# A change to a kernel

A Trainium2 kernel in raw Bass. Each change is traced through the code before it is run; then its result is given, and at the end why.

## The inputs

From the reference program:

~~~python
kernel_name = 'mk_pixart_seq_d2_seqx_r8_0aa68d'
~~~

The reference program's inputs, by name, type and shape:

~~~text
x: float32 [2, 512, 128]
cond_1024: float32 [2, 128]
ctx_1024: float32 [2, 77, 128]
L0_xcond_ln_gamma: float32 [128]
L0_xcond_ln_beta: float32 [128]
L0_xcond_Wq: float32 [128, 128]
L0_xcond_Wk: float32 [128, 128]
L0_xcond_Wv: float32 [128, 128]
L0_xcond_router_W: float32 [384, 3]
L0_xcond_router_b: float32 [3]
L0_xcond_e_w1: float32 [3, 384, 256]
L0_xcond_e_b1: float32 [3, 256]
L0_xcond_e_w2: float32 [3, 256, 128]
L0_xcond_e_b2: float32 [3, 128]
L0_xcond_gate_w1: float32 [384, 128]
L0_xcond_gate_b1: float32 [128]
L0_xcond_gate_w2: float32 [128, 128]
L0_xcond_gate_b2: float32 [128]
L0_xcond_out_w: float32 [128, 128]
L0_xcond_out_b: float32 [128]
L1_xcond_ada_w: float32 [128, 768]
L1_xcond_ada_b: float32 [768]
L1_xcond_qkv_w: float32 [128, 384]
L1_xcond_qkv_b: float32 [384]
L1_xcond_self_o_w: float32 [128, 128]
L1_xcond_self_o_b: float32 [128]
L1_xcond_norm2_g: float32 [128]
L1_xcond_norm2_b: float32 [128]
L1_xcond_q_w: float32 [128, 128]
L1_xcond_q_b: float32 [128]
L1_xcond_kv_w: float32 [128, 256]
L1_xcond_kv_b: float32 [256]
L1_xcond_cross_o_w: float32 [128, 128]
L1_xcond_cross_o_b: float32 [128]
L1_xcond_mlp_w1: float32 [128, 512]
L1_xcond_mlp_b1: float32 [512]
L1_xcond_mlp_w2: float32 [512, 128]
L1_xcond_mlp_b2: float32 [128]
~~~

## The kernel

This version passes the check below. Parts that the changes do not touch are left out, as marked.

~~~python
import concourse.bass as bass
from concourse import mybir
from contextlib import ExitStack
B, T, C, L = 2, 512, 128, 77
P = 128
NT = T // P
NEXP = 3
RH = 2 * C
HC = NEXP * RH // P + 1
NH = 16
D = C // NH
NTU = NT // 2
TU = NTU * P
NU = B * NT // NTU
HG = 8
NG = NH // HG
# ... lines 17 to 20 left out
VW = NH * VS + 32 - VS
NPART = 3
MROW = NPART * NPART * D
KS = 96
LP = 96
LN_EPS = (1e-5, 1e-6, 1e-6, 1e-6)
UNITS = 4
COLS = ["cond0", "cond1", "ln_gamma", "ln_beta", "e_b1_0", "e_b1_1", "e_b1_2", "e_b1_3", "e_b1_4", "e_b1_5",
        "gate_b1", "shift_msa", "scale_msa", "shift_mlp", "scale_mlp", "qkv_q", "qkv_k", "qkv_v", "norm2_g",
        "norm2_b", "q_b", "kv_k", "kv_v", "mlp_b1_0", "mlp_b1_1", "mlp_b1_2", "mlp_b1_3", "e_b2_0", "e_b2_1",
        "e_b2_2"]
# ... lines 32 to 41 left out
    at, found = 0, {}
# ... lines 43 to 46 left out
def mixed_expert_attention_kernel(nc, d_x, d_w, d_rows, d_router_b, d_ident, d_ident16, d_pad, d_out):
    F32, BF16 = mybir.dt.float32, mybir.dt.bfloat16
    ALU, ACT, AX = mybir.AluOpType, mybir.ActivationFunctionType, mybir.AxisListType.X
    with ExitStack() as ctx:
        def sb(name, shape, dt=F32):
            return ctx.enter_context(nc.sbuf_tensor(name, shape, dt))
# ... lines 53 to 57 left out
        router_b = sb("router_b", [P, NEXP])
# ... lines 59 to 61 left out
        at = [0]
# ... lines 63 to 67 left out
        hidden = carve(HC * T).rearrange("p (c n) -> p c n", c=HC)
# ... lines 69 to 71 left out
        def w(pack, name):
            a, z = spans(pack)[0][name]
            return w_hidden[:, a:z] if pack == "w_hidden" else w_tiles[pack][:, a:z]
        def col(name):
            return w("w_early", "cols")[:, COLS.index(name):COLS.index(name) + 1]
        def row(name):
            return rows[:, ROWS.index(name), :]
        ctxT = w("w_early", "ctxT")
        router_w = w("w_early", "router").rearrange("p (k e) -> p k e", k=3)
# ... lines 81 to 86 left out
        def hidden_w(c, k):
            if c == HC - 1:
                return gate_w1[:, k, :]
            return e_w1[:, c // 2, k, (c % 2) * P:(c % 2 + 1) * P]
        kT0 = sb("kT0", [P, B * L])
        score_w = sb("score_w", [P, B, L + NEXP])
        v0 = sb("v0", [LP, B, C])
        hidden_b = sb("hidden_b", [P, HC, B])
        router_bc = sb("router_bc", [P, B, NEXP])
        e_out_b = sb("e_out_b", [P, NEXP, C])
        e_out_w = sb("e_out_w", [P, NEXP * RH // P, C])
        silu_cond = sb("silu_cond", [P, B])
        ada_cols = sb("ada_cols", [P, 4, B])
        gates = sb("gates", [P, B, 2, C])
        o_bias = sb("o_bias", [P, 2, C])
# ... lines 102 to 105 left out
        stats = sb("stats", [P, B, NT, 6])
# ... lines 107 to 111 left out
        nT = [sb(f"nT{b}", [P, T]) for b in range(B)]
        red0 = sb("red0", [P, B, 3, NT])
        router_x = sb("router_x", [P, B, NT, NEXP])
        route = sb("route", [P, B, NT, NEXP])
        attn0T = [sb(f"attn0T{b}", [LP, T]) for b in range(B)]
        gate = sb("gate", [P, NT, C])
# ... lines 118 to 125 stand in the diff
        k_parts = sb("k_parts", [P, NPART, T], BF16)
        kcf = sb("kcf", [P, B * L])
# ... lines 128 to 136 left out
        Vc = [sb(f"Vc{b}", [LP, VW]) for b in range(B)]
# ... lines 138 to 147 left out
        k_scr = nc.dram_tensor("k_scr", (B, NPART, P, T), BF16, kind="Internal").ap()
        kc_scr = nc.dram_tensor("kc_scr", (NPART, P, B * L), BF16, kind="Internal").ap()
        ps = ctx.enter_context(nc.psum_tensor("ps", [P, 8, T], F32))
        MAX0, EXP0, PVB, MISC = 0, 2, 6, 7
        early_in, x_in, const_in, hidden_in, out_in, rows_in, attn_in, mlp_in, pad_in = (
            sem(n) for n in ("early_in", "x_in", "const_in", "hidden_in", "out_in", "rows_in", "attn_in", "mlp_in",
                             "pad_in"))
# ... lines 155 to 164 left out
        hid_raw, hid_ready, g2_raw, g2_sum, g2_tanh, e2_raw, e2_read, e_bias, x1_ready = (
            sem(n) for n in ("hid_raw", "hid_ready", "g2_raw", "g2_sum", "g2_tanh", "e2_raw", "e2_read", "e_bias",
                             "x1_ready"))
        q_raw, k_raw, v_raw, qf_ready, kf_ready, v_ready, q_hi, k_hi, q_split, k_split, kc_split = (
            sem(n) for n in ("q_raw", "k_raw", "v_raw", "qf_ready", "kf_ready", "v_ready", "q_hi", "k_hi",
                             "q_split", "k_split", "kc_split"))
        q_out, k_out, kc_out, kc_in = (sem(n) for n in ("q_out", "k_out", "kc_out", "kc_in"))
        q_in = [sem(f"q_in{i}") for i in range(2 * NU)]
        k_in = [sem(f"k_in{i}") for i in range(B * NG)]
# ... lines 174 to 178 left out
        hT_raw, hT_ready, o_raw, x_ready, xb_ready = (
# ... lines 180 to 194 stand in the diff
            return u * NTU // NT, slice(u * NTU % NT, u * NTU % NT + NTU)
        LAG = 2
        LEAD = 24
        GROUP_MAX = HG * NTU
        MAX_PER_TILE = GROUP_MAX // NT
        def plan():
            stages, tiles, groups = [], [], []
            due = {}
# ... lines 203 to 211 left out
            def more_maxima(n):
                nonlocal maxima
                for _ in range(n):
                    if maxima == GROUP_MAX * NU * NG:
                        break
                    stages.append(("max", maxima))
                    maxima += 1
                    if maxima % GROUP_MAX == 0:
                        split_maxima(("self",) + divmod(maxima // GROUP_MAX - 1, NG))
# ... lines 221 to 247 left out
            def close_slot():
                nonlocal slot
                for stage in sorted(due.pop(slot, []), key=lambda x: x[0] != "max_T"):
                    if stage[0] == "max_split":
                        split_maxima(stage[1])
                    else:
# ... lines 254 to 276 stand in the diff
                if crossing and crossing[0][0] <= slot and (left[0][3] == 0 if left else len(tiles) - weighed <= 1):
                    u = crossing.pop(0)[1]
# ... lines 279 to 304 left out
        STAGES, TILES, GROUPS = plan()
# ... lines 306 to 313 stand in the diff
        NORM_TURN.update({stage[1]: B + i for stage, i in turns("norm_T").items()})
        PROJECT_TURN = {stage[1]: i for stage, i in turns("project").items()}
        MLP_UP_TURN = turns("mlp_up")
        UP_BANK = [(MISC, MAX0)] * (NU // 2) + [(MAX0, MAX0 + 1)] * (NU // 2)
        MLP_TURN = {stage[1]: i for stage, i in turns("mlp_down").items()}
        BIAS_TURN = {(stage[0], stage[1]): i for stage, i in turns("project", "mlp_down").items()}
        def max_place(i):
            group, rest = divmod(i, GROUP_MAX)
# ... lines 322 to 330 left out
        def _(sp):
            sp.dma_start(w_tiles["w_early"][:, :], d_w["w_early"]).then_inc(early_in, 16)
# ... lines 333 to 338 left out
            sp.dma_start(w_tiles["w_out"][:, :], d_w["w_out"]).then_inc(out_in, 16)
            sp.dma_start(rows[:, :, :], d_rows.partition_broadcast(P)).then_inc(rows_in, 16)
            sp.dma_start(w_tiles["w_attn"][:, :], d_w["w_attn"]).then_inc(attn_in, 16)
# ... lines 342 to 351 left out
            def q_rows(u, n):
                for i in range(NPART):
                    sp.dma_start(Qs[u][NPART * D * i:NPART * D * (i + 1), :, :].rearrange("p h n -> p (h n)"),
                                 q_scr[n, i].rearrange("(d h) n -> d (h n)", d=D).unsqueeze(0)
                                 .to_broadcast([NPART, D, NH * TU])).then_inc(q_in[n], 16)
            def k_rows(b, g):
                for i in range(NPART):
                    sp.dma_start(Ks[b][NPART * D * i:NPART * D * (i + 1), g * HG:(g + 1) * HG, :]
                                 .rearrange("p h n -> p (h n)"),
                                 k_scr[b].rearrange("j (d h) n -> (j d) h n", d=D)[:, g * HG:(g + 1) * HG, :]
# ... lines 362 to 378 stand in the diff
                sp.dma_start(q_scr[NU + u].rearrange("i p n -> p i n"), q_parts[:, :, 0:TU]).then_inc(q_out, 16)
                sp.wait_ge(exp_raw, 2 * (last_tile(("self", u, NG - 1)) + 1))
                sp.wait_ge(q_out, 16 * Q_WRITES[("query", u)])
                q_rows(u, NU + u)
            sp.wait_ge(kc_split, 1)
            sp.dma_start(kc_scr.rearrange("i p n -> p i n"), kc_parts[:, :, :]).then_inc(kc_out, 16)
            sp.wait_ge(kc_out, 16)
            for i in range(NPART):
# ... lines 387 to 393 stand in the diff
                elif stage == "mlp_down":
                    b, tiles = unit_tiles(n)
                    sp.wait_ge(y_ready, MLP_TURN[n] + 1)
                    sp.dma_start(d_out[b].rearrange("(p t) c -> p t c", t=NT)[:, tiles, :],
                                 x_sb[:, b, tiles, :]).then_inc(out_done, 16)
            sp.wait_ge(out_done, 16 * NU)
        @block.gpsimd
        def _(pool):
            count = [0]
            def own(ins):
                count[0] += 1
                ins.then_inc(pool_own, 1)
                pool.wait_ge(pool_own, count[0])
            def tell(ins, signal, n):
                ins.then_inc(signal, 1)
                pool.wait_ge(signal, n)
# ... lines 410 to 434 left out
            def fold_gates(b):
                pool.wait_ge(con_sb, made("o_bias"))
                pool.wait_ge(mlp_in, 16)
                own(nc.gpsimd.tensor_tensor(self_o[:, b, :], w("w_attn", "self_o"), gates[:, b, 0, :], ALU.mult))
                own(nc.gpsimd.tensor_tensor(self_ob[:, b, :], o_bias[:, 0, :], gates[:, b, 0, :], ALU.mult))
                own(nc.gpsimd.tensor_tensor(mlp_w2g[:, b, :, :], mlp_w2,
# ... lines 441 to 453 stand in the diff
                    pool.wait_ge(x1_ready, b + 1)
                    bias = self_ob[:, b, :]
                elif kind == "cross":
                    pool.wait_ge(x_ready, PROJECT_TURN[("self", u)] + 1)
                    bias = o_bias[:, 1, :]
                else:
                    pool.wait_ge(x_ready, PROJECT_TURN[("cross", u)] + 1)
                    bias = mlp_b2g[:, b, :]
                turn = BIAS_TURN[(stage, u if kind == "mlp" else (kind, u))]
                tell(nc.gpsimd.tensor_tensor(x_bias[:, b, tiles, :], x_sb[:, b, tiles, :],
                                             bias.unsqueeze(1).to_broadcast([P, NTU, C]), ALU.add), xb_ready, turn + 1)
# ... lines 465 to 475 stand in the diff
                    add_bias(stage, "mlp", n)
        @block.scalar
        def _(act):
# ... lines 479 to 508 left out
            def hidden_layer(b, c):
                if c == 0:
                    act.wait_ge(con_sb, made("hidden_b"))
                    if b:
                        act.wait_ge(e2_raw, NT * b)
                act.wait_ge(hid_raw, HC * b + c + 1)
                nc.scalar.activation(hidden[:, c, :], ps[:, EXP0 + c % 4, :], ACT.Silu,
                                     bias=hidden_b[:, c, b:b + 1]).then_inc(hid_ready, 1)
# ... lines 517 to 534 stand in the diff
                    V[b][:, :, 0:NH * VS].rearrange("p t (h s) -> p t h s", s=VS)[:, :, :, 0:D],
                    ps[:, QKV_BANK[b][2], :].rearrange("p (t h d) -> p t h d", t=NT, d=D), ACT.Copy).then_inc(v_ready, 1)
            def maximum_rows(kind, u, g):
                n = SPLIT_TURN[("max_split", (kind, u, g))]
                h0, nh = (g * HG, HG) if kind == "self" else (0, NH)
                act.wait_ge(mT_raw, n + 1)
                if n >= 2:
                    act.wait_ge(m_in[n % 2], 16 * (n // 2))
                nc.scalar.activation(max_rows[0:NPART * nh, n % 2, :],
                                     ps[0:NPART * nh, MISC, :].bitcast(BF16)[:, 0:TU], ACT.Copy).then_inc(mT_ready, 1)
                act.wait_ge(mT_ready, n + 1)
                act.dma_start(Qs[u][MROW:MROW + NPART, h0:h0 + nh, :],
                              max_rows[0:NPART * nh, n % 2, :]).then_inc(m_in[n % 2], 16)
# ... lines 548 to 568 left out
            def gelu(u, j):
                act.wait_ge(m1_raw, MLP_UP_TURN[("mlp_up", (u, j))] + 1)
                for i in range(2):
                    c = 2 * j + i
                    nc.scalar.activation(mlp_h[u][:, c, :], ps[:, UP_BANK[u][j], i * TU:(i + 1) * TU],
                                         ACT.Gelu_apprx_tanh, bias=col(f"mlp_b1_{c}")).then_inc(m1_ready, 1)
            for stage, n in STAGES:
                if stage == "hidden":
                    hidden_layer(*n)
                elif stage == "gate":
# ... lines 579 to 586 stand in the diff
                    if n == (0, 0):
                        act.wait_ge(e2_raw, NT * B)
                    exps(*n)
                elif stage == "keep":
                    keep_values(*n)
# ... lines 592 to 598 stand in the diff
        def _(dve):
            count = [0]
            def own(ins):
                count[0] += 1
                ins.then_inc(vec_own, 1)
                dve.wait_ge(vec_own, count[0])
            def tell(ins, signal, n):
                ins.then_inc(signal, 1)
                dve.wait_ge(signal, n)
# ... lines 608 to 619 left out
            def norm_apply(k, n):
                b, tiles = norm_tiles(k, n)
                turn = NORM_TURN[(k, n)]
                dve.wait_ge(rstd_ready, turn + 1)
                before = [v for (k_, n_), v in NORM_TURN.items() if v < turn and norm_tiles(k_, n_)[0] == b]
                if before:
                    dve.wait_ge(nT_raw, max(before) + 1)
                for t in range(NT)[tiles]:
                    last = nc.vector.tensor_scalar(normed[b][:, t, :], x_sb[:, b, t, :], mean_var[:, b, t, 0:1],
                                                   rstd[:, b, t:t + 1], ALU.subtract, ALU.mult)
                last.then_inc(normed_ready, 1)
            def keep(name, *steps):
                dve.wait_ge(con_raw, made(name))
                for step in steps[:-1]:
                    own(step())
                tell(steps[-1](), con_sb, made(name))
            def grid(bank, a, n, p=P):
                return ps[0:p, bank, 0:a * n].rearrange("p (a n) -> p a n", a=a)
            def bank_of(name, a, n, p=P):
                return grid(con_bank(name), a, n, p)
# ... lines 640 to 645 left out
            own(nc.vector.memset(zero16[:, :], 0.0))
# ... lines 647 to 657 stand in the diff
                nc.vector.memset(V[b][:, :, :], 1.0).then_inc(ones_set, 1)
# ... lines 659 to 666 left out
            def first_softmax_norm(b):
# ... lines 668 to 670 left out
                tell(nc.vector.tensor_tensor(attn0[b][:, :, 0:L], attn0[b][:, :, 0:L],
                                             red0[:, b, 2, :].unsqueeze(2).to_broadcast([P, NT, L]), ALU.mult),
# ... lines 673 to 699 stand in the diff
                tell(nc.vector.tensor_tensor(
# ... lines 701 to 707 left out
            for b in range(B):
                r = route[:, b, :, :]
                dve.wait_ge(rt_exp, b + 1)
                own(nc.vector.tensor_reduce(red0[:, b, 1, :], r, axis=AX, op=ALU.add))
# ... lines 712 to 724 stand in the diff
                                                        rows[:, gate0:gate0 + 2, :], ALU.add) for b in range(B)])
                keep("o_bias", lambda: nc.vector.tensor_tensor(o_bias[:, :, :], bank_of("o_bias", 2, C), rows[:, o0:o0 + 2, :],
                                                               ALU.add))
                keep("kTc", lambda: nc.vector.tensor_scalar(kcf[:, :], ps[:, con_bank("kTc"), 0:B * L], col("kv_k"),
                                                            None, ALU.add))
                keep("Vc", *[
                    lambda b=b: nc.vector.tensor_copy(
                        Vc[b][0:L, 0:NH * VS].rearrange("p (h s) -> p h s", s=VS)[:, :, 0:D],
                        ps[0:L, con_bank("Vc"), b * C:(b + 1) * C].rearrange("p (h d) -> p h d", d=D)) for b in range(B)])
                own(nc.vector.tensor_copy(kc_parts[:, 0, :], kcf[:, :]))
                own(nc.vector.tensor_tensor(kc_rest[:, :], kcf[:, :], kc_parts[:, 0, :], ALU.subtract))
                own(nc.vector.tensor_copy(kc_parts[:, 1, :], kc_rest[:, :]))
                tell(nc.vector.tensor_tensor(kc_parts[:, 2, :], kc_rest[:, :], kc_parts[:, 1, :], ALU.subtract),
                     kc_split, 1)
            def gate_sum(b):
                dve.wait_ge(g2_raw, b + 1)
                if b:
                    dve.wait_ge(x1_ready, b)
# ... lines 743 to 783 stand in the diff
                dve.wait_ge(max_raw, turn + 1)
                nc.vector.tensor_reduce(neg_max[:, b, t, h:h + 1], ps[:, MAX0 + turn % 2, :], axis=AX, op=ALU.max,
                                        negate=True).then_inc(max_read, 1)
            def cross_maxima(u, i):
                b, tiles = unit_tiles(u)
                turn = MAX_TURN[("cross_max", (u, i))]
                dve.wait_ge(max_raw, turn + 1)
# ... lines 791 to 828 left out
            def output(u):
# ... lines 830 to 833 left out
                tell(nc.vector.tensor_tensor(x_sb[:, b, tiles, :], grid(MISC, NTU, C), x_bias[:, b, tiles, :],
# ... lines 835 to 855 stand in the diff
                    split_maxima(*n)
                elif stage == "values_T":
                    normalize_values(*n)
# ... lines 859 to 866 stand in the diff
                    output(n)
        @block.tensor
# ... lines 869 to 878 stand in the diff
                return nc.tensor.matmul(out, lhsT, rhs, start=start, stop=stop)
            def product(name, emit):
                bank = con_bank(name)
                claim(bank)
                emit(bank).then_inc(con_raw, 1)
                read_by(bank, con_sb, made(name))
# ... lines 885 to 906 left out
            pe.wait_ge(con_sb, made("score_w"))
            for b in range(B):
                pe.wait_ge(nT_ready, b + 1)
                claim(SIDE[b])
                for t in range(NT):
                    last = mm(ps[:, SIDE[b], t * P:t * P + L + NEXP], nT[b][:, tiles_of(t)], score_w[:, b, :])
# ... lines 913 to 924 stand in the diff
            def chunk_products(bank, n, lhsT, rhs):
                for i in range(n):
                    last = mm(ps[:, bank, i * C:(i + 1) * C], lhsT(i), rhs(i))
                return last
            def hidden_layer(b, c):
# ... lines 930 to 932 left out
                mm(ps[:, bank, :], hidden_w(c, 1), evT[b], start=False).then_inc(hid_raw, 1)
                read_by(bank, hid_ready, HC * b + c + 1)
            for b in range(B):
                pe.wait_ge(s0_norm, b + 1)
                claim(SIDE[b])
                for t in range(NT):
# ... lines 939 to 958 stand in the diff
                for t in range(NT):
# ... lines 960 to 962 left out
            def gate_output(b):
                pe.wait_ge(hid_ready, HC * (b + 1))
                claim(PVB)
                for t in range(NT):
                    last = mm(ps[:, PVB, tiles_of(t)], hidden[:, HC - 1, tiles_of(t)], w("w_out", "gate_w2"))
                last.then_inc(g2_raw, 1)
                read_by(PVB, g2_sum, b + 1)
            def expert_output(b, t):
                pe.wait_ge(con_sb, made("e_out_w1"))
                bank = OUT_BANK[b][t]
                claim(bank)
                for e in range(NEXP):
                    for k in range(2):
                        last = mm(ps[:, bank, e * C:(e + 1) * C], hidden[:, 2 * e + k, tiles_of(t)],
# ... lines 977 to 997 stand in the diff
                    for j, k in enumerate(ADA_COLS):
# ... lines 999 to 1004 stand in the diff
                                                              lambda i: w("w_attn", ("self_o", "cross_o")[i])))
                product("kTc", lambda bank: mm(ps[:, bank, 0:B * L], w("w_attn", "kv_k"), ctxT))
                product("Vc", lambda bank: per_sequence(bank, w("w_attn", "kv_v")))
# ... lines 1008 to 1115 left out
                mm(ps[:, MISC, 0:TU], w("w_attn", "q_w"), nT[b][:, tiles.start * P:tiles.stop * P]).then_inc(q_raw, 1)
# ... lines 1117 to 1138 left out
                read_by(MISC, y_ready, MLP_TURN[u] + 1)
            for stage, n in STAGES:
# ... lines 1141 to 1155 stand in the diff
                    self_max_scores(n)
# ... lines 1157 to 1207 left out
    parts = {
        "cols": np.stack([columns[n] for n in COLS], axis=1),
        "ctxT": a["ctx_1024"].transpose(2, 0, 1).reshape(C, B * L),
        "WqT": l0["Wq"].T, "Wk": l0["Wk"], "Wv": l0["Wv"], "router": rows_first(l0["router_W"], 3),
        "gate_w1": rows_first(l0["gate_w1"], 3),
        "e_w1": l0["e_w1"].reshape(NEXP, 3, P, RH).transpose(2, 0, 1, 3).reshape(P, -1),
# ... lines 1214 to 1237 left out
~~~

## The check

Each version is built for the chip and then run in the instruction-level simulator with its race detector on. The run must end, and the outputs must be finite and agree with the reference within bounds. A version can fail by a data race, a semaphore race, a deadlock, NaN or inf, wrong values, a read of memory that it has not written, or a refusal by the build. The simulator fills memory that was never written with NaN and refuses most reads of bytes that still belong to an earlier tile. The race detector takes semaphore waits and drains, with what follows from them, as order. Queue order serves between TensorE's matmuls and transposes, except in the row-tile case below; on another engine it does not order a compute instruction's write after an earlier compute instruction's read, whatever the distance. It also counts as data races, when nothing orders them, two engines on one PSUM bank and 32-partition quadrant, reads included; two matmuls from different row tiles of one tiling mode into one bank and quadrant; and two Pool instructions in which different Q7 cores both read or both write the same 16 partitions, the cores being counted from each operand's start partition. A wait on an engine's compute instruction covers its earlier compute instructions. Most reads of SBUF or PSUM bytes last written under another tensor's name are refused, padding included.

## Change 1, to the kernel above

~~~diff
--- before.py
+++ after.py
@@ -118,8 +118,6 @@
         routed = sb("routed", [P, NT, C])
         pool_tmp = sb("pool_tmp", [P, NT, C])
         x_bias = sb("x_bias", [P, B, NT, C])
-        qf = sb("qf", [P, T])
-        kf = sb("kf", [P, T])
         q_rest = sb("q_rest", [P, T])
         k_rest = sb("k_rest", [P, T])
         q_parts = sb("q_parts", [P, NPART, T], BF16)
@@ -180,15 +178,15 @@
             sem(n) for n in ("hT_raw", "hT_ready", "o_raw", "x_ready", "xb_ready"))
         m1_raw, m1_ready, m2_raw, y_ready, out_done = (
             sem(n) for n in ("m1_raw", "m1_ready", "m2_raw", "y_ready", "out_done"))
-        CON = ["kT0", "score_w", "v0", "hidden_b", "e_out_b", "e_out_w0", "e_out_w1", "ada", "gates", "o_bias",
-               "kTc", "Vc"]
+        CON = ["kT0", "score_w", "v0", "hidden_b", "router_b", "e_out_b", "e_out_w0", "e_out_w1", "ada", "gates",
+               "o_bias", "kTc", "Vc"]
         def made(name):
             return CON.index(name) + 1
         def con_bank(name):
             return MAX0 + CON.index(name) % 2
         SIDE = (MISC, PVB)
         OUT_BANK = [[MAX0 + t % 2 for t in range(NT)], [EXP0 + t for t in range(NT)]]
-        QKV_BANK = [(PVB, MISC, MAX0), (PVB, MISC, PVB)]
+        QKV_BANK = [(PVB, MISC, MAX0), (MISC, MISC, MISC)]
         def spread(column):
             return column.to_broadcast([P, P])
         def unit_tiles(u):
@@ -254,23 +252,26 @@
                         stages.append(stage)
                 slot += 1
             stages.extend(("hidden", (0, c)) for c in range(4))
-            stages.append(("weights", 0))
+            stages += [("weights", 0), ("weights", 1)]
             stages.extend(("hidden", (0, c)) for c in range(4, HC))
             stages.append(("gate", 0))
             stages.extend(("expert", (0, t)) for t in range(NT))
             stages += [("gated", 0), ("stats", (1, 0))]
             stages.extend(("hidden", (1, c)) for c in range(4))
-            stages += [("apply", (1, 0)), ("norm_T", (1, 0)), ("hidden", (1, 4)), ("qkv", 0), ("split", 0)]
+            stages += [("apply", (1, 0)), ("norm_T", (1, 0)), ("hidden", (1, 4)), ("keys", 0), ("queries", 0), ("values", 0),
+                       ("weights", 2)]
             stages.extend(("hidden", (1, c)) for c in range(5, HC))
             stages.append(("gate", 1))
             stages.extend(("expert", (1, t)) for t in range(NT))
-            stages += [("gated", 1), ("stats", (1, 1))]
-            more_maxima(3)
+            stages.append(("gated", 1))
+            more_maxima(GROUP_MAX)
+            stages.append(("stats", (1, 1)))
+            stages.extend(due.pop(1))
+            more_maxima(4)
             stages += [("apply", (1, 1)), ("norm_T", (1, 1))]
-            more_maxima(GROUP_MAX - 3)
-            stages += [("qkv", 1), ("split", 1)]
-            stages.extend(due.pop(1))
-            more_maxima(LEAD - GROUP_MAX)
+            more_maxima(LEAD - GROUP_MAX - 4)
+            for at, stage in ((1, "keys"), (3, "queries"), (5, "values")):
+                due.setdefault(at, []).append((stage, 1))
             left = [("self", u, g, kt) for u in range(NU) for g in range(NG) for kt in range(NT)]
             weighed = 0
             while left or due or crossing or weighed < len(tiles):
@@ -306,8 +307,8 @@
         def turns(*kinds):
             return {stage: i for i, stage in enumerate(x for x in STAGES if x[0] in kinds)}
         MAX_TURN = turns("max", "cross_max")
-        B_SPLITS = turns("split", "query")
-        Q_WRITES = {stage: sum(2 if x[0] == "split" else 1 for x in list(B_SPLITS)[:i + 1])
+        B_SPLITS = turns("queries", "query")
+        Q_WRITES = {stage: sum(2 if x[0] == "queries" else 1 for x in list(B_SPLITS)[:i + 1])
                     for stage, i in B_SPLITS.items()}
         SPLIT_TURN = turns("max_split")
         NORM_TURN = {(k, b): b for k, b in ((0, 0), (0, 1))}
@@ -362,17 +363,17 @@
                                  .rearrange("a h n -> a (h n)")).then_inc(k_in[NG * b + g], 16)
             def restack_self(b):
                 units = (2 * b, 2 * b + 1)
-                sp.wait_ge(q_split, B_SPLITS[("split", b)] + 1)
+                sp.wait_ge(k_split, b + 1)
+                sp.dma_start(k_scr[b].rearrange("i p n -> p i n"), k_parts[:, :, :]).then_inc(k_out, 16)
+                sp.wait_ge(q_split, B_SPLITS[("queries", b)] + 1)
                 for u in units:
                     sp.dma_start(q_scr[u].rearrange("i p n -> p i n"),
                                  q_parts[:, :, u % 2 * TU:(u % 2 + 1) * TU]).then_inc(q_out, 16)
-                sp.wait_ge(k_split, b + 1)
-                sp.dma_start(k_scr[b].rearrange("i p n -> p i n"), k_parts[:, :, :]).then_inc(k_out, 16)
-                sp.wait_ge(q_out, 16 * Q_WRITES[("split", b)])
+                sp.wait_ge(k_out, 16 * (b + 1))
+                k_rows(b, 0)
+                sp.wait_ge(q_out, 16 * Q_WRITES[("queries", b)])
                 q_rows(units[0], units[0])
-                sp.wait_ge(k_out, 16 * (b + 1))
-                for g in range(NG):
-                    k_rows(b, g)
+                k_rows(b, 1)
                 q_rows(units[1], units[1])
             def restack_cross(u):
                 sp.wait_ge(q_split, B_SPLITS[("query", u)] + 1)
@@ -387,7 +388,7 @@
                 sp.dma_start(Kc[NPART * D * i:NPART * D * (i + 1), :, :, 0:L].rearrange("p h b n -> p (h b) n"),
                              kc_scr.rearrange("j (d h) (b n) -> (j d) (h b) n", d=D, b=B)).then_inc(kc_in, 16)
             for stage, n in STAGES:
-                if stage == "split":
+                if stage == "queries":
                     restack_self(n)
                 elif stage == "query":
                     restack_cross(n)
@@ -441,13 +442,6 @@
                                             gates[:, b, 1, :].unsqueeze(1).to_broadcast([P, MC, C]), ALU.mult))
                 tell(nc.gpsimd.tensor_tensor(mlp_b2g[:, b, :], row("mlp_b2"), gates[:, b, 1, :], ALU.mult),
                      folded, b + 1)
-            def split_k(b):
-                pool.wait_ge(kf_ready, b + 1)
-                pool.wait_ge(k_hi, b + 1)
-                own(nc.gpsimd.tensor_tensor(k_rest[:, :], kf[:, :], k_parts[:, 0, :], ALU.subtract))
-                own(nc.gpsimd.tensor_tensor(k_parts[:, 1, :], kf[:, :], k_parts[:, 0, :], ALU.subtract))
-                tell(nc.gpsimd.tensor_tensor(k_parts[:, 2, :], k_rest[:, :], k_parts[:, 1, :], ALU.subtract),
-                     k_split, b + 1)
             def add_bias(stage, kind, u):
                 b, tiles = unit_tiles(u)
                 if kind == "self":
@@ -465,11 +459,9 @@
             for stage, n in STAGES:
                 if stage == "stats":
                     inverse_deviation(*n)
-                elif stage == "split":
-                    split_k(n)
-                    if n == 0:
-                        fold_gates(0)
-                        fold_gates(1)
+                elif stage == "weights" and n == 2:
+                    fold_gates(0)
+                    fold_gates(1)
                 elif stage == "project":
                     add_bias(stage, *n)
                 elif stage == "mlp_down":
@@ -517,18 +509,20 @@
             def gate_tanh(b):
                 act.wait_ge(g2_sum, b + 1)
                 nc.scalar.activation(gate[:, :, :], gate[:, :, :], ACT.Tanh, scale=0.5).then_inc(g2_tanh, 1)
-            def high_part_q(stage, width):
+            def high_part_q(stage, bank, bias, width):
                 turn = B_SPLITS[stage]
-                act.wait_ge(qf_ready, turn + 1)
+                act.wait_ge(q_raw, turn + 1)
                 if turn:
                     act.wait_ge(q_out, 16 * Q_WRITES[list(B_SPLITS)[turn - 1]])
-                nc.scalar.activation(q_parts[:, 0, 0:width], qf[:, 0:width], ACT.Copy).then_inc(q_hi, 1)
-            def attention_inputs(b):
-                high_part_q(("split", b), T)
-                act.wait_ge(kf_ready, b + 1)
+                nc.scalar.activation(q_parts[:, 0, 0:width], ps[:, bank, 0:width], ACT.Identity,
+                                     bias=bias).then_inc(q_hi, 1)
+            def high_part_k(b):
                 if b:
                     act.wait_ge(k_out, 16 * b)
-                nc.scalar.activation(k_parts[:, 0, :], kf[:, :], ACT.Copy).then_inc(k_hi, 1)
+                act.wait_ge(k_raw, b + 1)
+                nc.scalar.activation(k_parts[:, 0, :], ps[:, QKV_BANK[b][1], :], ACT.Identity,
+                                     bias=col("qkv_k")).then_inc(k_hi, 1)
+            def keep_v(b):
                 act.wait_ge(v_raw, b + 1)
                 act.wait_ge(ones_set, B)
                 nc.scalar.activation(
@@ -579,8 +573,12 @@
                     gate_tanh(n)
                 elif stage == "norm_T":
                     norm_affine(*n)
-                elif stage == "split":
-                    attention_inputs(n)
+                elif stage == "keys":
+                    high_part_k(n)
+                elif stage == "queries":
+                    high_part_q(("queries", n), QKV_BANK[n][0], col("qkv_q"), T)
+                elif stage == "values":
+                    keep_v(n)
                 elif stage == "max_T":
                     maximum_rows(*n)
                 elif stage == "exp":
@@ -592,7 +590,7 @@
                 elif stage == "heads_T":
                     keep_headsT(PROJECT_TURN[n])
                 elif stage == "query":
-                    high_part_q(("query", n), TU)
+                    high_part_q(("query", n), MISC, col("q_b"), TU)
                 elif stage == "mlp_up":
                     gelu(*n)
         @block.vector
@@ -647,11 +645,11 @@
             norm_stats(0, 0)
             keep("kT0", lambda: nc.vector.tensor_copy(kT0[:, :], ps[:, con_bank("kT0"), 0:B * L]))
             norm_stats(0, 1)
+            norm_apply(0, 0)
             keep("score_w",
                  lambda: nc.vector.tensor_copy(score_w[:, :, L:L + NEXP],
                                                router_w[:, 0:1, :].to_broadcast([P, B, NEXP])),
                  lambda: nc.vector.tensor_copy(score_w[:, :, 0:L], bank_of("score_w", B, L)))
-            norm_apply(0, 0)
             norm_apply(0, 1)
             keep("v0", lambda: nc.vector.tensor_copy(v0[0:L, :, :], bank_of("v0", B, C, L)))
             for b in range(B):
@@ -673,27 +671,19 @@
                      s0_norm, b + 1)
             for b in range(B):
                 first_softmax(b)
-            dve.wait_ge(const_in, 48)
-            keep("hidden_b",
-                 lambda: nc.vector.tensor_tensor(
-                     hidden_b[:, :, :], bank_of("hidden_b", HC, B),
-                     w("w_early", "cols")[:, COLS.index("e_b1_0"):COLS.index("e_b1_0") + HC].unsqueeze(2)
-                     .to_broadcast([P, HC, B]), ALU.add),
-                 lambda: nc.vector.tensor_tensor(
-                     router_bc[:, :, :],
-                     ps[:, con_bank("hidden_b"), 16:16 + B * NEXP].rearrange("p (b e) -> p b e", b=B),
-                     router_b[:, :].unsqueeze(1).to_broadcast([P, B, NEXP]), ALU.add))
             for b in range(B):
                 first_softmax_norm(b)
             for b in range(B):
                 dve.wait_ge(s0T_raw, b + 1)
                 nc.vector.tensor_copy(attn0T[b][:, :], ps[0:LP, SIDE[b], :]).then_inc(s0T_ready, 1)
-            dve.wait_ge(rows_in, 16)
-            keep("e_out_b", lambda: nc.vector.tensor_tensor(
-                e_out_b[:, :, :], bank_of("e_out_b", NEXP, C),
-                row("out_b").unsqueeze(1).to_broadcast([P, NEXP, C]), ALU.add))
-            keep("e_out_w0", lambda: nc.vector.tensor_copy(e_out_w[:, 0:4, :], bank_of("e_out_w0", 4, C)))
-            keep("e_out_w1", lambda: nc.vector.tensor_copy(e_out_w[:, 4:6, :], bank_of("e_out_w1", 2, C)))
+            keep("hidden_b", lambda: nc.vector.tensor_tensor(
+                hidden_b[:, :, :], bank_of("hidden_b", HC, B),
+                w("w_early", "cols")[:, COLS.index("e_b1_0"):COLS.index("e_b1_0") + HC].unsqueeze(2)
+                .to_broadcast([P, HC, B]), ALU.add))
+            dve.wait_ge(const_in, 48)
+            keep("router_b", lambda: nc.vector.tensor_tensor(
+                router_bc[:, :, :], bank_of("router_b", B, NEXP),
+                router_b[:, :].unsqueeze(1).to_broadcast([P, B, NEXP]), ALU.add))
             for b in range(B):
                 dve.wait_ge(rt_raw, b + 1)
                 r = route[:, b, :, :]
@@ -712,13 +702,21 @@
                 own(nc.vector.reciprocal(red0[:, b, 2, :], red0[:, b, 1, :]))
                 tell(nc.vector.tensor_tensor(r, r, red0[:, b, 2, :].unsqueeze(2).to_broadcast([P, NT, NEXP]),
                                              ALU.mult), rt_ready, b + 1)
-            def folded_weights():
+            def expert_weights():
+                dve.wait_ge(rows_in, 16)
+                keep("e_out_b", lambda: nc.vector.tensor_tensor(
+                    e_out_b[:, :, :], bank_of("e_out_b", NEXP, C),
+                    row("out_b").unsqueeze(1).to_broadcast([P, NEXP, C]), ALU.add))
+                keep("e_out_w0", lambda: nc.vector.tensor_copy(e_out_w[:, 0:4, :], bank_of("e_out_w0", 4, C)))
+                keep("e_out_w1", lambda: nc.vector.tensor_copy(e_out_w[:, 4:6, :], bank_of("e_out_w1", 2, C)))
+            def condition_columns():
                 shift0 = COLS.index("shift_msa")
                 keep("ada",
                      lambda: nc.vector.tensor_tensor(
                          ada_cols[:, :, :], bank_of("ada", 4, B),
                          w("w_early", "cols")[:, shift0:shift0 + 4].unsqueeze(2).to_broadcast([P, 4, B]), ALU.add),
                      lambda: nc.vector.tensor_scalar(ada_cols[:, 1:4:2, :], ada_cols[:, 1:4:2, :], 1.0, None, ALU.add))
+            def folded_weights():
                 gate0, o0 = ROWS.index("gate_msa"), ROWS.index("self_o_b")
                 keep("gates", *[
                     lambda b=b: nc.vector.tensor_tensor(gates[:, b, :, :], bank_of("gates", 2 * B, C)[:, 2 * b:2 * b + 2, :],
@@ -743,41 +741,47 @@
                 tell(nc.vector.tensor_tensor(gate[:, :, :], grid(PVB, NT, C),
                                              row("gate_b2").unsqueeze(1).to_broadcast([P, NT, C]), ALU.add),
                      g2_sum, b + 1)
-            def expert_sum(b, t):
-                n = NT * b + t
-                if t == 0:
+            def expert_sum(b, pair):
+                if pair == 0:
                     dve.wait_ge(e_bias, b + 1)
-                dve.wait_ge(e2_raw, n + 1)
                 for e in range(NEXP):
-                    ins = nc.vector.scalar_tensor_tensor(
-                        routed[:, t, :], ps[:, OUT_BANK[b][t], e * C:(e + 1) * C], route[:, b, t, e:e + 1],
-                        x_bias[:, b, t, :] if e == 0 else routed[:, t, :], op0=ALU.mult, op1=ALU.add)
-                    own(ins) if e < NEXP - 1 else tell(ins, e2_read, n + 1)
+                    for t in (2 * pair, 2 * pair + 1):
+                        n = NT * b + t
+                        if e == 0:
+                            dve.wait_ge(e2_raw, n + 1)
+                        ins = nc.vector.scalar_tensor_tensor(
+                            routed[:, t, :], ps[:, OUT_BANK[b][t], e * C:(e + 1) * C], route[:, b, t, e:e + 1],
+                            x_bias[:, b, t, :] if e == 0 else routed[:, t, :], op0=ALU.mult, op1=ALU.add)
+                        if e == NEXP - 1:
+                            ins.then_inc(e2_read, 1)
+                    if e < NEXP - 1:
+                        own(ins)
+                dve.wait_ge(e2_read, n + 1)
             def gated_sum(b):
                 dve.wait_ge(g2_tanh, b + 1)
                 own(nc.vector.scalar_tensor_tensor(routed[:, :, :], gate[:, :, :], 1.0, routed[:, :, :],
                                                    op0=ALU.add, op1=ALU.mult))
                 tell(nc.vector.scalar_tensor_tensor(x_sb[:, b, :, :], routed[:, :, :], 0.5, x_sb[:, b, :, :],
                                                     op0=ALU.mult, op1=ALU.add), x1_ready, b + 1)
-            def keep_q(stage, bank, bias, width):
+            def lower_parts(parts, rest, bank, bias, width):
+                hi, mid, lo = (parts[:, i, 0:width] for i in range(NPART))
+                for out_ in (rest[:, 0:width], mid):
+                    ins = nc.vector.scalar_tensor_tensor(out_, ps[:, bank, 0:width], bias, hi, op0=ALU.add,
+                                                         op1=ALU.subtract)
+                return ins, lambda: nc.vector.tensor_tensor(lo, rest[:, 0:width], mid, ALU.subtract)
+            def split_q(stage, bank, bias, width):
                 n = B_SPLITS[stage]
-                dve.wait_ge(q_raw, n + 1)
-                tell(nc.vector.tensor_scalar(qf[:, 0:width], ps[:, bank, 0:width], bias, None, ALU.add),
-                     qf_ready, n + 1)
-            def split_q(stage, width):
-                n = B_SPLITS[stage]
-                hi, mid, lo = (q_parts[:, i, 0:width] for i in range(NPART))
                 dve.wait_ge(q_hi, n + 1)
-                own(nc.vector.tensor_tensor(q_rest[:, 0:width], qf[:, 0:width], hi, ALU.subtract))
-                own(nc.vector.tensor_tensor(mid, qf[:, 0:width], hi, ALU.subtract))
-                tell(nc.vector.tensor_tensor(lo, q_rest[:, 0:width], mid, ALU.subtract), q_split, n + 1)
-            def queries_and_keys(b):
-                keep_q(("split", b), QKV_BANK[b][0], col("qkv_q"), T)
-                dve.wait_ge(k_raw, b + 1)
+                ins, lowest = lower_parts(q_parts, q_rest, bank, bias, width)
+                tell(ins, qf_ready, n + 1)
+                tell(lowest(), q_split, n + 1)
+            def split_k(b):
+                dve.wait_ge(k_hi, b + 1)
                 if b:
                     dve.wait_ge(k_split, b)
-                tell(nc.vector.tensor_scalar(kf[:, :], ps[:, QKV_BANK[b][1], :], col("qkv_k"), None, ALU.add),
-                     kf_ready, b + 1)
+                ins, lowest = lower_parts(k_parts, k_rest, QKV_BANK[b][1], col("qkv_k"), T)
+                tell(ins, kf_ready, b + 1)
+                tell(lowest(), k_split, b + 1)
             def self_maxima(i):
                 b, t, h = max_place(i)
                 turn = MAX_TURN[("max", i)]
@@ -835,21 +839,22 @@
                                              ALU.add), y_ready, n + 1)
             for stage, n in STAGES:
                 if stage == "weights":
-                    folded_weights()
+                    (expert_weights, condition_columns, folded_weights)[n]()
                 elif stage == "gate":
                     gate_sum(n)
                 elif stage == "expert":
-                    expert_sum(*n)
+                    if n[1] % 2:
+                        expert_sum(n[0], n[1] // 2)
                 elif stage == "gated":
                     gated_sum(n)
                 elif stage == "stats":
                     norm_stats(*n)
                 elif stage == "apply":
                     norm_apply(*n)
-                elif stage == "qkv":
-                    queries_and_keys(n)
-                elif stage == "split":
-                    split_q(("split", n), T)
+                elif stage == "keys":
+                    split_k(n)
+                elif stage == "queries":
+                    split_q(("queries", n), QKV_BANK[n][0], col("qkv_q"), T)
                 elif stage == "max":
                     self_maxima(n)
                 elif stage == "max_split":
@@ -859,8 +864,7 @@
                 elif stage == "project":
                     residual(*n)
                 elif stage == "query":
-                    keep_q(("query", n), MISC, col("q_b"), TU)
-                    split_q(("query", n), TU)
+                    split_q(("query", n), MISC, col("q_b"), TU)
                 elif stage == "cross_max":
                     cross_maxima(*n)
                 elif stage == "mlp_down":
@@ -869,10 +873,10 @@
         def _(pe):
             reader = {}
             def claim(bank):
-                if bank in reader:
-                    pe.wait_ge(*reader[bank])
-            def read_by(bank, signal, n):
-                reader[bank] = (signal, n)
+                for signal, n in reader.get(bank, ()):
+                    pe.wait_ge(signal, n)
+            def read_by(bank, signal, n, *others):
+                reader[bank] = ((signal, n),) + others
             def tiles_of(t):
                 return slice(t * P, (t + 1) * P)
             def mm(out, lhsT, rhs, start=True, stop=True):
@@ -913,12 +917,12 @@
                 last.then_inc(s0_raw, 1)
                 read_by(SIDE[b], s0_sub, b + 1)
             def hidden_bias(bank):
-                cond = w("w_early", "cols")[:, 0:B]
                 for c in range(HC):
-                    mm(ps[:, bank, B * c:B * (c + 1)], hidden_w(c, 2), cond)
+                    last = mm(ps[:, bank, B * c:B * (c + 1)], hidden_w(c, 2), w("w_early", "cols")[:, 0:B])
+                return last
+            def router_bias(bank):
                 for b in range(B):
-                    last = mm(ps[:, bank, 16 + NEXP * b:16 + NEXP * (b + 1)], spread(col(f"cond{b}")),
-                              router_w[:, 2, :])
+                    last = mm(ps[:, bank, NEXP * b:NEXP * (b + 1)], spread(col(f"cond{b}")), router_w[:, 2, :])
                 return last
             pe.wait_ge(hidden_in, 16)
             product("hidden_b", hidden_bias)
@@ -939,20 +943,13 @@
                     last = nc.tensor.transpose(ps[0:LP, SIDE[b], tiles_of(t)], attn0[b][:, t, :], ident[:, :])
                 last.then_inc(s0T_raw, 1)
                 read_by(SIDE[b], s0T_ready, b + 1)
-            pe.wait_ge(out_in, 16)
-            product("e_out_b", lambda bank: chunk_products(bank, NEXP, lambda i: spread(col(f"e_b2_{i}")),
-                                                           lambda i: w("w_out", "out_w")))
+            product("router_b", router_bias)
             pe.wait_ge(con_sb, made("v0"))
             for b in range(B):
                 pe.wait_ge(s0T_ready, b + 1)
                 claim(SIDE[b])
                 mm(ps[:, SIDE[b], :], v0[:, b, :], attn0T[b][:, :]).then_inc(ev_raw, 1)
                 read_by(SIDE[b], ev_ready, b + 1)
-            e_w2T = w("w_out", "e_w2T")
-            product("e_out_w0", lambda bank: chunk_products(bank, 4, lambda i: e_w2T[:, tiles_of(i)],
-                                                            lambda i: w("w_out", "out_w")))
-            product("e_out_w1", lambda bank: chunk_products(bank, 2, lambda i: e_w2T[:, tiles_of(4 + i)],
-                                                            lambda i: w("w_out", "out_w")))
             for b in range(B):
                 pe.wait_ge(ev_ready, b + 1)
                 claim(SIDE[b])
@@ -977,21 +974,34 @@
                                   e_out_w[:, 2 * e + k, :], start=k == 0, stop=k == 1)
                 last.then_inc(e2_raw, 1)
                 read_by(bank, e2_read, NT * b + t + 1)
-            def queries_keys_values(b):
+            def keys(b):
+                bank = QKV_BANK[b][1]
                 pe.wait_ge(nT_ready, NORM_TURN[(1, b)] + 1)
-                banks = QKV_BANK[b]
-                claim(banks[0])
-                mm(ps[:, banks[0], :], w("w_attn", "wq"), nT[b][:, :]).then_inc(q_raw, 1)
-                read_by(banks[0], qf_ready, B_SPLITS[("split", b)] + 1)
-                claim(banks[1])
-                mm(ps[:, banks[1], :], w("w_attn", "wk"), nT[b][:, :]).then_inc(k_raw, 1)
-                read_by(banks[1], kf_ready, b + 1)
-                claim(banks[2])
+                claim(bank)
+                mm(ps[:, bank, :], w("w_attn", "wk"), nT[b][:, :]).then_inc(k_raw, 1)
+                read_by(bank, kf_ready, b + 1)
+            def queries(b):
+                bank = QKV_BANK[b][0]
+                claim(bank)
+                mm(ps[:, bank, :], w("w_attn", "wq"), nT[b][:, :]).then_inc(q_raw, 1)
+                read_by(bank, qf_ready, B_SPLITS[("queries", b)] + 1)
+            def values(b):
+                bank = QKV_BANK[b][2]
+                claim(bank)
                 for t in range(NT):
-                    last = mm(ps[:, banks[2], tiles_of(t)], nT[b][:, tiles_of(t)], w("w_attn", "wv"))
+                    last = mm(ps[:, bank, tiles_of(t)], nT[b][:, tiles_of(t)], w("w_attn", "wv"))
                 last.then_inc(v_raw, 1)
-                read_by(banks[2], v_ready, b + 1)
-            def fold_weights():
+                read_by(bank, v_ready, b + 1)
+            def fold_expert_weights():
+                e_w2T = w("w_out", "e_w2T")
+                pe.wait_ge(out_in, 16)
+                product("e_out_b", lambda bank: chunk_products(bank, NEXP, lambda i: spread(col(f"e_b2_{i}")),
+                                                               lambda i: w("w_out", "out_w")))
+                product("e_out_w0", lambda bank: chunk_products(bank, 4, lambda i: e_w2T[:, tiles_of(i)],
+                                                                lambda i: w("w_out", "out_w")))
+                product("e_out_w1", lambda bank: chunk_products(bank, 2, lambda i: e_w2T[:, tiles_of(4 + i)],
+                                                                lambda i: w("w_out", "out_w")))
+            def condition_columns():
                 pe.wait_ge(attn_in, 16)
                 pe.wait_ge(silu_done, 1)
                 def ada_columns(bank):
@@ -999,6 +1009,7 @@
                         last = mm(ps[:, bank, B * j:B * (j + 1)], ada_w[:, k, :], silu_cond[:, :])
                     return last
                 product("ada", ada_columns)
+            def fold_weights():
                 product("gates", lambda bank: chunk_products(bank, 2 * B, lambda i: spread(silu_cond[:, i // 2:i // 2 + 1]),
                                                              lambda i: ada_w[:, ADA_ROWS[i % 2], :]))
                 product("o_bias", lambda bank: chunk_products(bank, 2, lambda i: spread(col(("qkv_v", "kv_v")[i])),
@@ -1141,15 +1152,19 @@
                 if stage == "hidden":
                     hidden_layer(*n)
                 elif stage == "weights":
-                    fold_weights()
+                    (fold_expert_weights, condition_columns, fold_weights)[n]()
                 elif stage == "gate":
                     gate_output(n)
                 elif stage == "expert":
                     expert_output(*n)
                 elif stage == "norm_T":
                     transpose_normed(*n)
-                elif stage == "qkv":
-                    queries_keys_values(n)
+                elif stage == "keys":
+                    keys(n)
+                elif stage == "queries":
+                    queries(n)
+                elif stage == "values":
+                    values(n)
                 elif stage == "max":
                     if n == 0:
                         pe.wait_ge(pad_in, 16 * (B + NU + 1))
~~~

### Trace

1. Hunks in diff order.
- `qf`, `kf` tiles dropped.
- `CON` gains `"router_b"`; `QKV_BANK[1]` becomes all MISC.
- `plan()`: three `weights` stages, `keys`/`queries`/`values` replace `qkv`/`split`, maxima prologue 16+4+4, b=1 projections placed in `due` at slots 1, 3, 5.
- `B_SPLITS`, `Q_WRITES` keyed on `queries`.
- SP `restack_self` reordered (k_out, q_out, k_in, q_in).
- Pool loses `split_k`; `fold_gates` moves to `weights` 2.
- ACT: high parts taken from PSUM by Identity with bias; `keep_v` separate.
- DVE: `norm_apply(0,0)` earlier, `hidden_b`/`router_b` separate and later, weights in three functions, `expert_sum` by pairs, `lower_parts` from PSUM.
- PE: `claim`/`read_by` with tuples, products moved, three projection functions.

2. `CON` counts. The indices are kT0 0, score_w 1, v0 2, hidden_b 3, router_b 4, e_out_b 5, e_out_w0 6, e_out_w1 7, ada 8, gates 9, o_bias 10, kTc 11, Vc 12. PE issues hidden_b, router_b, then per stage (5,6,7), (8), (9..12). DVE keeps in the same order, so `con_raw` and `con_sb` both reach `made(name)` in step.

3. Could the later keep of hidden_b deadlock PE? Its product claims bank 1, whose reader is score_w (`con_sb` 2), already kept. PE then transposes on `s0_norm`, which DVE gives before the hidden_b keep. router_b claims bank 0, reader v0 (3), also kept earlier. Then `s0T_ready`, told before hidden_b on DVE. No cycle. DVE reads `cols` without the `const_in` wait now, but `con_raw` 4 comes from PE, which read `cols` for that product; the SBUF `router_b` read still follows `dve.wait_ge(const_in, 48)`. Columns: 7*2 = 14 and 2*3 = 6, each at the bank's start, as `bank_of` reads them.

4. `norm_apply(0, 0)` before score_w: it waits `rstd_ready` 1, and `norm_stats(0, 0)` precedes it. Its `before` list is empty. Pool's rstd lines are left out; nothing printed ties them to score_w.

5. Moved input waits. `rows_in` now sits in `expert_weights` (weights 0), which precedes `gate_sum(0)` and the `gates` keep. `out_in` on PE is in weights 0, before `gate_output(0)` reads `gate_w2`. `attn_in` and `silu_done` are in weights 1, before `ada`, `gates` and `keys`. `expert_output` waits `con_sb` 8, met in weights 0.

6. Banks MAX0/MAX0+1. e_out_w0 bank 0, e_out_w1 bank 1, ada bank 0. Expert (0,0) claims con_sb 9, (0,1) claims 8, (0,2) claims `e2_read` 1, (0,3) claims 2. `values(0)` on bank 0 claims e2_read 3. gates on bank 1 claims e2_read 4, o_bias on bank 0 claims `v_ready` 1, kTc con_sb 10, Vc 11. The first maxima then claim Vc and kTc. Each claim names the last reader.

7. `expert_sum` pairs: could PE wait on a pair that waits on PE? DVE skips t=0 and on t=1 waits e2_raw 1 and 2, needing banks 0 and 1 only; both are free. For e=0, t=0 and t=1 issue; `own(ins)` waits the t=1 instruction, and a wait on a compute instruction covers earlier compute instructions on the engine, so e=1 reads finished `routed` for both. At e=2 both increment `e2_read`, in one engine's order. PE (0,2) enters bank 0 at e2_read 1 while DVE reads bank 1: a different bank. Middle pair boundary: `dve.wait_ge(e2_read, n + 1)` is 2 after pair 0, 4 after pair 1, 8 at the end of b=1, before `gated_sum`. Closed. Earlier `routed` readers end in a waited `x1_ready`.

8. `lower_parts`. Sequence for keys(0): PE `k_raw` 1; ACT waits it, reads MISC, writes `k_parts[:,0]`, `k_hi` 1; DVE waits `k_hi` and reads MISC twice, into `k_rest` and `mid`. `tell(ins, kf_ready, 1)` is on the second, covering the first, so `lowest()` reads both finished. Does PE's claim on `kf_ready` alone cover ACT's read? ACT's read precedes `k_hi`, which precedes DVE's reads, so yes; the same chain keeps ACT and DVE off the bank together. The Trainium skill's PSUM page counts simultaneous reads of one bank and quadrant as collisions; here `k_hi` separates them.

9. Operands. ACT: PSUM fp32 in, `[P,1]` SBUF bias, BF16 SBUF out: legal. DVE: in0 PSUM, scalar SBUF, in1 BF16 SBUF; only one PSUM tensor, as that page demands, all from partition 0. The bias column was loaded before PE could raise `q_raw`. The old `hi`, `mid`, `lo` arithmetic is kept: (ps+bias)-hi, then rest-mid.

10. Reuse of parts. For queries(1), ACT waits `q_out` at 16*2 = 32, the DMAs of b=0, before rewriting `q_parts`; DVE's writes follow via `q_hi`. The query stages after add 1 each to a base of 4, and the previous count is always waited. For keys(1) ACT waits `k_out` 16. `q_rest`/`k_rest` readers ended in waited `q_split`/`k_split`. SP takes `q_split`, `k_split` after the lowest part, hence after all three.

11. SP: `sp.wait_ge(kc_split, 1)` stands before the stage loop, and kc_split now comes only after queries(0) on DVE. Does anything up to there need SP's restack? keys(0) and queries(0) take no `k_out`/`q_out` wait (`if b:`, `if turn:`), values(0) needs `ones_set` and `v_raw`. `fold_gates` waits o_bias, made in weights 2, and Pool's next stage is stats (1,1). `k_rows(0,0)`, `q_rows`, `k_rows(0,1)` keep separate semaphores. No cycle.

12. `plan()`: GROUP_MAX is 8*2 = 16, LEAD 24. Sixteen maxima trigger `split_maxima(("self",0,0))`; its body is left out, yet `due.pop(1)` follows those sixteen maxima as it did before. Then 4, then 24-16-4 = 4: total 24, no second group (32). Afterwards key 1 is recreated by `setdefault`. `close_slot` appends `keys` at 1, `queries` at 3, `values` at 5. Is b=1 read before that? Unit 2 maxima start at 64; with 40 remaining after 24, at four per tile, that is about tile 10, and unit 2 tiles begin at 16. The slot advance lines are left out, but the margins are wide.

13. Slots 1 to 5 all use MISC for b=1. Each projection claims the last MISC reader: keys whatever held it, queries at least the reader set since `kf_ready` 2, values likewise after `qf_ready`. All engines follow `STAGES`, so ACT, DVE and PE meet in the same order. `nT[1]`, a separate tile, is next rewritten for the cross norm of b=1, after unit 2's projection, which needs v_ready 2.

14. `claim` iterates a tuple of pairs and `read_by` always stores one, so the unchanged calls work. `e_out_b`'s Pool reader is left out; it can only be delayed to weights 0, before `expert_sum` waits `e_bias`. PVB: queries(0) claims its prior reader, and `gate_output(1)` claims `qf_ready` 1, given earlier on DVE.

15. No fault found. The riskiest new access is DVE reading the projection bank that ACT has just read, with PE refilling MISC; `dve.wait_ge(k_hi, b + 1)` and `read_by(bank, kf_ready, b + 1)` close it. Residual risk lies in left-out schedule lines. The forecast is a pass.

Verdict before the run: it passes the check (chance of passing: 87 in 100).

### Result

The version passed the check.

## Why change 1 passed

A near version deadlocked:

~~~text
DeadlockException: Deadlock detected!
simulate(): machine quiescent with 46 timeline(s) still parked — deadlock:
  core 0 I-1123: parked on SemWait { wait: SyncWait { sync_type: semaphore, id: 172, ant_name: Some("max_raw"), wait_mode: sem_ge_imm, wait_value: Some(31), wait_reg: None }, receive_overhead_ns: 7 }
  core 0 I-2089: parked on SemWait { wait: SyncWait { sync_type: semaphore, id: 148, ant_name: Some("qf_ready"), wait_mode: sem_ge_imm, wait_value: Some(2), wait_reg: None }, receive_overhead_ns: 29 }
~~~

From that version to this one (the hunks that bear on the fault; 8 others are left out):

~~~diff
--- before.py
+++ after.py
@@ -187,5 +187,5 @@
         SIDE = (MISC, PVB)
         OUT_BANK = [[MAX0 + t % 2 for t in range(NT)], [EXP0 + t for t in range(NT)]]
-        QKV_BANK = [(PVB, MISC, MAX0), (PVB, MISC, PVB)]
+        QKV_BANK = [(PVB, MISC, MAX0), (MISC, MISC, MISC)]
         def spread(column):
             return column.to_broadcast([P, P])
@@ -270,5 +271,6 @@
             stages += [("apply", (1, 1)), ("norm_T", (1, 1))]
             more_maxima(LEAD - GROUP_MAX - 4)
-            due[2], due[4] = [("qkv", 1)], [("split", 1)]
+            for at, stage in ((1, "keys"), (3, "queries"), (5, "values")):
+                due.setdefault(at, []).append((stage, 1))
             left = [("self", u, g, kt) for u in range(NU) for g in range(NG) for kt in range(NT)]
             weighed = 0
@@ -848,7 +852,8 @@
                 elif stage == "apply":
                     norm_apply(*n)
-                elif stage == "split":
+                elif stage == "keys":
                     split_k(n)
-                    split_q(("split", n), QKV_BANK[n][0], col("qkv_q"), T)
+                elif stage == "queries":
+                    split_q(("queries", n), QKV_BANK[n][0], col("qkv_q"), T)
                 elif stage == "max":
                     self_maxima(n)
@@ -970,18 +975,22 @@
                 last.then_inc(e2_raw, 1)
                 read_by(bank, e2_read, NT * b + t + 1)
-            def queries_keys_values(b):
+            def keys(b):
+                bank = QKV_BANK[b][1]
                 pe.wait_ge(nT_ready, NORM_TURN[(1, b)] + 1)
-                banks = QKV_BANK[b]
-                claim(banks[1])
-                mm(ps[:, banks[1], :], w("w_attn", "wk"), nT[b][:, :]).then_inc(k_raw, 1)
-                read_by(banks[1], kf_ready, b + 1)
-                claim(banks[0])
-                mm(ps[:, banks[0], :], w("w_attn", "wq"), nT[b][:, :]).then_inc(q_raw, 1)
-                read_by(banks[0], qf_ready, B_SPLITS[("split", b)] + 1)
-                claim(banks[2])
+                claim(bank)
+                mm(ps[:, bank, :], w("w_attn", "wk"), nT[b][:, :]).then_inc(k_raw, 1)
+                read_by(bank, kf_ready, b + 1)
+            def queries(b):
+                bank = QKV_BANK[b][0]
+                claim(bank)
+                mm(ps[:, bank, :], w("w_attn", "wq"), nT[b][:, :]).then_inc(q_raw, 1)
+                read_by(bank, qf_ready, B_SPLITS[("queries", b)] + 1)
+            def values(b):
+                bank = QKV_BANK[b][2]
+                claim(bank)
                 for t in range(NT):
-                    last = mm(ps[:, banks[2], tiles_of(t)], nT[b][:, tiles_of(t)], w("w_attn", "wv"))
+                    last = mm(ps[:, bank, tiles_of(t)], nT[b][:, tiles_of(t)], w("w_attn", "wv"))
                 last.then_inc(v_raw, 1)
-                read_by(banks[2], v_ready, b + 1)
+                read_by(bank, v_ready, b + 1)
             def fold_expert_weights():
                 e_w2T = w("w_out", "e_w2T")
@@ -1151,6 +1160,10 @@
                 elif stage == "norm_T":
                     transpose_normed(*n)
-                elif stage == "qkv":
-                    queries_keys_values(n)
+                elif stage == "keys":
+                    keys(n)
+                elif stage == "queries":
+                    queries(n)
+                elif stage == "values":
+                    values(n)
                 elif stage == "max":
                     if n == 0:
~~~

The easiest place to break is sequence 1's projections, now threaded between self-attention maxima. All engines walk `STAGES` in order. A PE claim on DVE's reader therefore hangs if DVE, before that read, must pass a stage that waits on PE work issued after the claim.

In the near version, `due[2], due[4] = [("qkv", 1)], [("split", 1)]` put all three PE products in one stage and DVE's reads in a later one. With `QKV_BANK[1] = (PVB, MISC, PVB)`, `claim(banks[2])` for the values waits on the queries' reader, `qf_ready` 2. DVE raises that only at `split`, and maxima lie between the two stages. The message shows waits on `max_raw` 31 and `qf_ready` 2. Likely these are DVE at maximum turn 30 and PE inside `queries_keys_values(1)`, with PE issuing that maximum only afterwards. The rule comes from the code: in-order stages on each engine plus `claim`.

Here `((1, "keys"), (3, "queries"), (5, "values"))` makes each product its own stage, and DVE runs `split_k` and `split_q` under the same names. All three use MISC, so queries claim `kf_ready` 2 and values `qf_ready` 2, each raised in an earlier stage, or the reader of a MISC use that comes in between. The kernel before the change had the same banks, but its DVE raised `qf_ready` in the `qkv` stage itself, through `keep_q`, and `("qkv", 1), ("split", 1)` were adjacent, with no maxima between.

The trace in hindsight. The forecast was right. Step 13 came nearest to the point: each projection claims the previous MISC reader, and all engines meet the stages in one order. It does not spell out the cycle that a late DVE read would make, nor that DVE's reads stand under the products' own stage names, which is what excludes it. Steps 12 and 13 leaned on left-out lines for slot advance and for the reuse of `nT[1]`; step 4 on unseen Pool lines; step 14 on the unseen Pool reader of `e_out_b`. The pass settles those for this simulator run. It says nothing about a chip; not run there.

To carry over. When a product and its PSUM read are moved into a schedule that every engine walks in order, check that the read behind each bank claim can be reached without any work that the claiming engine issues only after the claim; a read in an earlier stage meets this.
